# A change to a kernel

A Trainium2 kernel in raw Bass. Each change is traced through the code before it is run; then its result is given, and at the end why.

## The inputs

From the reference program:

~~~python
kernel_name = 'mk_decoder_preln_d1_seqx_r8_3b52e6'
~~~

The reference program's inputs, by name, type and shape:

~~~text
x: float32 [16, 64, 256]
ctx_512: float32 [16, 64, 64]
L0_attn_wq_codes: float32 [256, 2048]
L0_attn_wq_scales: float32 [8, 2048]
L0_attn_bq: float32 [2048]
L0_attn_wk_codes: float32 [256, 2048]
L0_attn_wk_scales: float32 [8, 2048]
L0_attn_bk: float32 [2048]
L0_attn_wv_codes: float32 [256, 2048]
L0_attn_wv_scales: float32 [8, 2048]
L0_attn_bv: float32 [2048]
L0_attn_wo_codes: float32 [2048, 256]
L0_attn_wo_scales: float32 [64, 256]
L0_attn_bo: float32 [256]
L0_xattn_Wq: float32 [2048, 256]
L0_xattn_w_kc_q: float32 [16, 128, 192]
L0_xattn_w_kc_kv: float32 [16, 128, 64]
L0_xattn_W_qr: float32 [16, 192, 64]
L0_xattn_W_kr: float32 [16, 64, 64]
L0_xattn_Wo: float32 [256, 2048]
L0_ffn_Wg: float32 [16, 256]
L0_ffn_W1: float32 [16, 176, 256]
L0_ffn_W3: float32 [16, 176, 256]
L0_ffn_W2: float32 [16, 256, 176]
L0_ffn_Ws1: float32 [352, 256]
L0_ffn_Ws3: float32 [352, 256]
L0_ffn_Ws2: float32 [256, 352]
~~~

## The kernel

This version passes the check below. Parts that the changes do not touch are left out, as marked.

~~~python
from contextlib import ExitStack
import concourse.bass as bass
from concourse import mybir
F = mybir.dt.float32
R = mybir.dt.float32r
ALU = mybir.AluOpType
ACT = mybir.ActivationFunctionType
AX = mybir.AxisListType.X
NT = 8
NH = 16
NU = 18
INV_SQRT_D = 128.0 ** -0.5
NE = 16
NB = 47
NF = NE
# ... lines 16 to 27 left out
BY_TANH = 8
DIRECT = 4
RINGED = (6, 2)
BLOCKS_OF = [min(NF + 4 * t + 3, NB - DIRECT) for t in range(NT)]
# ... lines 32 to 38 stand in the diff
        if s + 2 < NB:
# ... lines 40 to 70 stand in the diff
        ("values", 0, 2), ("outs", 0, 0), ("parts", 0, 2), ("weights_qk", 2, None), ("v", 1, 2),
        ("values", 0, 3), ("norm", 0, (4, 5)), ("v_out", 1, 2), ("parts", 0, 3), ("v", 1, 3), ("v_out", 1, 3),
        ("scales", 2, 1), ("scales", 2, 2), ("outs", 0, 1), ("scores", 1), ("weights_v", 2),
        ("center", 0, (4, 5)), ("context_turn",), ("outs", 0, 2), ("probs", 1), ("qk", 2, 0), ("exp", 1),
        ("qk", 2, 1), ("qk", 2, 2), ("qk", 2, 3), ("turn", 1, 0), ("v", 2, 0), ("turn", 1, 1), ("values", 1, 0),
# ... lines 76 to 116 left out
def middle():
    yield from [
# ... lines 119 to 185 left out
        ("low", 13, 1), ("block_back", 10), ("block_hidden", 12), ("block_turn", 14), ("low", 14, 0),
        ("low", 14, 1), ("block_back", 11), ("block_down", 9), ("low", 15, 0), ("expert", 15), ("fetch", 19),
        ("block_back", 12), ("block_turn", 15), ("block_hidden", 13), ("block_down", 10), ("low", 15, 1),
        ("block_hidden", 14), ("block_down", 11), ("fetch", 20), ("block_down", 12), ("block_back", 13),
        ("block_turn", 16), ("fetch", 21), ("block_hidden", 15), ("block_down", 13), ("block_turn", 17),
# ... lines 191 to 205 stand in the diff
        yield from step
    yield ("finish",)
ORDER = list(stage_order())
# ... lines 209 to 221 left out
    def wait_ge(self, sem, n):
        if n > self.seen.get(sem.name, 0):
            self.eng.wait_ge(sem, n)
            self.seen[sem.name] = n
class Banks:
    def __init__(self, ap, sem):
        self.ap = [ap[:, 512 * b:512 * b + 512] for b in range(8)]
        self.full = [sem(f"bank{b}_full") for b in range(8)]
        self.drained = [sem(f"bank{b}_drained") for b in range(8)]
        self.turn, self.fills, self.slot = [0] * 8, [0] * 8, {}
        self.lent, self.second = {}, {}
    def place(self, b, *name, steps=1):
        self.turn[b] += 1
        self.fills[b] += steps
        self.slot[name] = b, self.turn[b], self.fills[b]
        return self.ap[b], self.turn[b] - 1
# ... lines 238 to 242 left out
    def two(self, *name):
        return self.slot[name][0], self.second[name]
    def of(self, *name):
        return self.ap[self.slot[name][0]]
# ... lines 247 to 249 left out
    def filled(self, *name):
        b, _, n = self.slot[name]
        return self.full[b], n
    def emptied(self, *name):
        b, n, _ = self.slot[name]
        return self.drained[b], n
    def drain(self, *name):
        return self.drained[self.slot[name][0]]
def b3(t2, c):
    return t2.rearrange("p (a c) -> p a c", c=c)
# ... lines 260 to 264 left out
def program(nc, x, codes, scl, woc, wos, bq, bk, bv, bo, tabs, cks, plan, empty, kvc, wqr, wkr, kckv, wot,
            wqx, kcq, wg, w13, w2, ex, out):
    with ExitStack() as ctx:
        def sem(name):
            return ctx.enter_context(nc.semaphore(name))
        def at(name, offset, shape, dt=F):
            return nc.alloc_sbuf_tensor_at(name, shape, dt, offset=offset)
        ofs = [(nc.sbuf_base + 31) // 32 * 32]
# ... lines 273 to 280 left out
        xs = keep("xs", [128, NT, 256])
        yv_at = ofs[0]
        xTh = keep("xTh", [128, 2, 1024], R)
        xTl = keep("xTl", [128, 2, 1024], R)
# ... lines 285 to 298 stand in the diff
        half = keep("half", [128, 1])
        eps = keep("eps", [128, 1])
        rst = keep("rst", [128, 4])
# ... lines 302 to 311 left out
        xh = keep("xh", [128, 4, 256])
        cst = keep("cst", [128, 221])
        bias_rows = [cksb[0:2, :, :].rearrange("p a s -> p (a s)"), cst[0:2, 0:128]]
        MF = ofs[0]
        raw = [at(f"raw{i}", MF + 12288 * i, [128, 3, 2, 512]) for i in range(2)]
# ... lines 317 to 319 left out
        W = at("W", R1, [128, 2, 3, 2048], R)
        Ah = at("Ah", R1, [128, 2, 2, 1536], R)
        Al = at("Al", R1 + 24576, [128, 2, 2, 1536], R)
        R2 = R1 + 49152
        R3 = R2 + 36864
# ... lines 325 to 342 left out
        def corner(k):
            def take(name, shape, dt=F):
                size = 4
                for d in shape[1:]:
                    size *= d
                size = (size + 31) // 32 * 32
                assert spare[2 * k] + size <= spare[2 * k + 1]
                spare[2 * k] += size
                return at(name, spare[2 * k] - size, shape, dt)
# ... lines 352 to 363 left out
        yv = [at(f"yv{i}", yv_at + 4096 * i, [128, 4, 256]) for i in range(4)]
        wo = at("wo", R2, [128, NH, 256], R)
        S2 = R2 + 16384
        sclB = at("sclB", S2, [128, 3, 2, 512])
        wor = at("wor", S2 + 12288, [128, 4, 256])
        wob = at("wob", S2 + 16384, [128, 4, 256])
# ... lines 370 to 391 left out
        PT = [at(f"PT{i}", R3 + 32768 + 2048 * i, [128, 512]) for i in range(2)]
        OTh = [at(f"OTh{i}", R3 + 36864 + 2048 * i, [128, 512], R) for i in range(2)]
        OTl = [at(f"OTl{i}", R3 + 40960 + 2048 * i, [128, 512], R) for i in range(2)]
        qP = [at("qP0", R3, [128, 8, 512]), at("qP1", R2 + 16896, [128, 8, 512])]
        tt = [at(f"tt{i}", R3 + 16384 + 2048 * i, [128, 512]) for i in range(4)]
# ... lines 397 to 405 stand in the diff
            size = 4 * shape[1]
            ring[0] += n * size
            assert ring[0] <= sm_end
# ... lines 409 to 422 left out
        rows_of = nc.dram_tensor("rows_of_experts", (SPARE + 128, ROW), F).ap()
        parts_of = nc.dram_tensor("parts_of_tokens", (4 * 1024, 256), F).ap()
        tri128 = cst[:, 0:128]
        late, thr, list_at, weight_at = cst[:, 128:128 + NL], cst[:, 160:168], cst[:, 168:169], cst[:, 169:170]
        dst_id = cst[:, 173:205].bitcast(i32)
        count16 = cst[:, 205:221]
# ... lines 429 to 440 stand in the diff
        d_ex = [sem(f"expert{i}_in") for i in range(NE)]
        d_scat = [sem(f"tile{t}_out") for t in range(NT)]
# ... lines 443 to 451 stand in the diff
        s_mx, s_exp, s_sum, s_rs = sem("row_max"), sem("exp"), sem("row_sum"), sem("row_inverse")
        s_pb, s_match = sem("probs"), sem("matches")
        s_ot_hi, s_outs, s_x2, s_xb = sem("ot_hi"), sem("outs"), sem("x2"), sem("x_bias")
        s_kvt, s_kv2 = sem("kv_turned"), sem("kv2")
# ... lines 456 to 464 left out
        s_bsl, s_bx_hi, s_bt_hi, s_one = (sem(n) for n in ("bsilu", "bx_hi", "bt_hi", "one"))
        s_sum4 = sem("sum4")
        s_sl, s_sl2, s_gt_hi, s_y = sem("silu"), sem("silu2"), sem("gt_hi"), sem("y")
# ... lines 468 to 478 stand in the diff
            return [b3(t[:, 512 * n:512 * n + 512], 64) for n in range(2)]
        def by_side(t):
            sides = t[:, :].rearrange("p (h a k) -> p a h k", a=2, h=8)
# ... lines 482 to 490 left out
        def tensor_program():
# ... lines 492 to 500 left out
            def take(*name, steps=1):
                b = ring.pop(0)
                ring.append(b)
                free(b)
                return b, ps.place(b, *name, steps=steps)[0]
            def warm(n):
# ... lines 507 to 516 stand in the diff
                g, hq = divmod(c, 4)
                for i in range(4):
                    te.wait_ge(*ps.emptied("xT", 0, 4 * g + i))
                te.wait_ge(*wqk(hq, h))
                for m in range(2):
                    b, ap = take("qk", c, h, m)
                    n = 0
                    for kt in range(2):
                        for xp in (xTh, xTl):
                            mm = pe.matmul(ap, W[:, kt, m, 512 * hq + 128 * h:512 * hq + 128 * h + 128],
                                           xp[:, kt, 512 * g:512 * g + 512], start=(n == 0), stop=(n == 3))
                            n += 1
                    mm.then_inc(ps.full[b], 1)
            def v(c, i):
# ... lines 531 to 536 stand in the diff
                    for xp in (xTh, xTl):
                        mm = pe.matmul(ap, xp[:, kt, 128 * t:128 * t + 128], W[:, kt, 2, 512 * hq:512 * hq + 512],
                                       start=(n == 0), stop=(n == 3))
                        n += 1
                mm.then_inc(ps.full[b], 1)
            def scores(c):
                for h in range(4):
                    for m in range(2):
                        te.wait_ge(*ps.emptied("qk", c, h, m))
# ... lines 546 to 567 left out
            def values(c, i):
# ... lines 569 to 574 left out
                else:
                    two = ring[0:2]
# ... lines 577 to 611 left out
            def bias():
# ... lines 613 to 674 left out
            def quarters(g, q, first):
                k, (n0, n1) = 12 * g + 3 * q, (("lat", g, 2 * q + n) for n in range(2))
                tiles = [rp[(k + i) % 6] for i in range(3)]
                parts = (((n0, 0, 0, 0), (n0, 0, 1, 1), (n1, 1, 2, 1), (n1, 1, 3, 2)) if first else
# ... lines 679 to 830 left out
            def piece(b, o, size):
                return EW[:, weights[b] + o:weights[b] + o + size] if b < NF else EW[:, bass.ds(weights[b] + o, size)]
            def block_hidden(b):
# ... lines 834 to 850 left out
            def block_back(b):
# ... lines 852 to 856 left out
                pe.transpose(ap[:, 128:256], bgg[b % 2][:, 128:256], ident[:, :]).then_inc(ps.full[4 + b % 2], 1)
            def block_down(b):
# ... lines 859 to 866 left out
                pe.matmul(ap[:, 0:256], hi[:, 128:256], piece(b, 2176, 256), start=False,
                          stop=True).then_inc(ps.full[6 + b % 2], 1)
            def direct(k):
                b = NB - DIRECT + k
                ap, free = ps.place(1, "direct", k)
                if k == 0:
                    te.wait_ge(ps.drained[1], free)
# ... lines 874 to 888 stand in the diff
                    "query_weights": query_weights, "rotate": rotate, "latents": latents,
                    "latents_end": latents_end,
# ... lines 891 to 893 left out
                    "block_turn": block_turn, "block_hidden": block_hidden, "block_back": block_back,
                    "block_down": block_down}
            for name, *where in ORDER:
                if name in part:
                    part[name](*where)
# ... lines 899 to 908 stand in the diff
                    sc_.wait_ge(*ps.filled("v", 3 + 4 * (t // 4), 3))
                if s == 2:
                    sc_.wait_ge(*ps.emptied("lat", t // 4, 7))
                act(xTh[:, :, 128 * t:128 * t + 128], b3(ps.of("xT", s, t)[:, 0:256], 128),
                    ACT.Copy).then_inc(s_xT_hi, 1)
            def qk(c, h):
                i = 4 * (c % 4) + h
                sc_.wait_ge(d_cst, 48)
                if c > 0:
                    sc_.wait_ge(*ps.filled("s", c - 1, 1))
                sc_.wait_ge(*ps.filled("qk", c, h, 0))
                act(qT[:, h, :], ps.of("qk", c, h, 0), ACT.Identity,
                    bias=bqs[:, i:i + 1]).then_inc(ps.drain("qk", c, h, 0), 1)
                if h < 3:
                    sc_.wait_ge(*ps.filled("qk", c, h, 1))
                    act(kT[:, h, :], ps.of("qk", c, h, 1), ACT.Identity,
                        bias=bks[:, i:i + 1]).then_inc(ps.drain("qk", c, h, 1), 1)
            def v_out(c, i):
                if i % 2 == 0:
# ... lines 928 to 930 left out
                    act(V[:, i, :], ps.of("v", c, i), ACT.Copy).then_inc(ps.drain("v", c, i), 1)
            def exp(c):
                for n in range(2):
                    sc_.wait_ge(*ps.emptied("s", c, n))
                    part_ = by_bank(sm)[n]
                    act(part_, part_, ACT.Exp, scale=INV_SQRT_D).then_inc(s_exp, 1)
            def turn(c, i):
                sc_.wait_ge(*ps.filled("turn", c, i))
                sc_.wait_ge(s_ptz, 2)
# ... lines 940 to 946 left out
                act(dst[64:128, :, 1:4:2, :], src[64:128], ACT.Copy).then_inc(ps.drain("turn", c, i), 1)
            def parts(c, i):
                sc_.wait_ge(*ps.filled("pv", c, i))
                sc_.wait_ge(s_outs, 4 * c + i - 1)
                for of, src in values_of(c, i):
# ... lines 952 to 957 stand in the diff
                        ACT.Copy).then_inc(ps.drain("kv", q), 1)
            def query_key_blocks():
                sc_.wait_ge(s_wv_pool, 3)
                for pair in range(2):
                    for odd in range(2):
                        sc_.wait_ge(*ps.filled("mb", 2 * pair + odd))
                        act(Mb[:, 2 * pair:2 * pair + 2, odd, :, :].rearrange("p q k c -> p q (k c)"),
                            b3(ps.of("mb", 2 * pair + odd), 256), ACT.Copy).then_inc(ps.drain("mb", 2 * pair + odd), 1)
            def out_blocks():
                for q in range(4):
                    sc_.wait_ge(*ps.filled("fb", q))
                    act(Fb[:, 2 * q:2 * q + 2, :], b3(ps.of("fb", q), 256), ACT.Copy).then_inc(ps.drain("fb", q), 1)
            def query_weights(m):
                for h in (2 * m, 2 * m + 1):
                    sc_.wait_ge(*ps.filled("aw", h))
                    sc_.wait_ge(*ps.filled("v", 7, 3))
                    act(Ah[:, :, :, 96 * h:96 * h + 96],
                        ps.of("aw", h)[:, 0:384].rearrange("p (k a d) -> p k a d", k=2, a=2),
                        ACT.Copy).then_inc(s_aw_hi, 1)
# ... lines 977 to 984 left out
            def cross_exp(t):
                for n in range(2):
                    sc_.wait_ge(*ps.emptied("cs", t, n))
                    part_ = by_side(sm_of(t))[n]
# ... lines 989 to 1005 left out
            def route(n, part):
                if part == 0:
                    some = GROUPS[n][1]
                    sc_.wait_ge(*ps.emptied("lg", n))
                    part_ = work[n > 0].ex_l[:, 0:some, :]
# ... lines 1011 to 1037 left out
            def hidden(t):
                for u in range(2):
# ... lines 1040 to 1042 left out
                    act(sl[t % 2][:, u, :], ps.of("h", t, u)[:, 0:176], ACT.Tanh if t < BY_TANH else ACT.Silu,
                        scale=0.5 if t < BY_TANH else 1.0).then_inc(s_sl, 1)
            def turn_hidden(t):
# ... lines 1046 to 1048 left out
                act(gTh[t % 2][:, :], ps.of("gt", t)[:, 0:384], ACT.Copy).then_inc(s_gt_hi, 1)
            def block_turn(b):
# ... lines 1051 to 1053 left out
                act(xgh[b % 2][:, :], ps.of("bx", b)[:, 0:256], ACT.Copy).then_inc(s_bx_hi, 1)
            def block_hidden(b):
# ... lines 1056 to 1059 left out
            def block_back(b):
# ... lines 1061 to 1063 left out
                act(bth[b % 2][:, :], ps.of("bt", b)[:, 0:256], ACT.Copy).then_inc(s_bt_hi, 1)
            def block_down(b):
                sc_.wait_ge(*ps.filled("by", b))
                if b >= 4:
# ... lines 1068 to 1074 stand in the diff
                    "split2": split2, "copies": copies, "expert_in": expert_in, "expert": expert, "hidden": hidden,
                    "turn_hidden": turn_hidden, "block_turn": block_turn, "block_hidden": block_hidden,
                    "block_back": block_back, "block_down": block_down}
            for name, *where in ORDER:
                if name in part:
                    part[name](*where)
        def vector_program():
            ve = Engine(nc.vector)
            tt_, ts_, red = nc.vector.tensor_tensor, nc.vector.tensor_scalar, nc.vector.tensor_reduce
            copy, stt = nc.vector.tensor_copy, nc.vector.scalar_tensor_tensor
            def norm(s, tiles):
# ... lines 1086 to 1092 stand in the diff
                        ve.wait_ge(*ps.emptied("co", t))
                    nc.vector.bn_stats(bst[:, t % 4, 0:6], xs[:, t, :]).then_inc(s_bn, 1)
# ... lines 1095 to 1100 stand in the diff
                    tt_(bst[:, t % 4, 7:8], bst[:, t % 4, 7:8], eps[:, :], ALU.add).then_inc(s_var, 1)
            def center(s, tiles):
# ... lines 1103 to 1108 stand in the diff
                    elif s > 0:
                        ve.wait_ge(*ps.filled("xT", s - 1, t + 4))
                    if s == 2 and t >= 4:
# ... lines 1112 to 1127 stand in the diff
                else:
                    ve.wait_ge(d_head_scl, 16)
                    part_ = sclB[:, 0:2, :, 256:512]
                nc.vector.stream_shuffle(part_, part_, [0] * 32).then_inc(s_scl, 1)
            def weights_qk(hq, h):
                if hq != 1:
                    return
# ... lines 1135 to 1148 stand in the diff
                    ve.wait_ge(d_cst, 48)
                    if c > 0:
                        ve.wait_ge(*ps.filled("s", c - 1, 1))
                    ve.wait_ge(*ps.filled("qk", c, h, 1))
                    ts_(kT[:, h, :], ps.of("qk", c, h, 1), bks[:, i:i + 1], None,
                        ALU.add).then_inc(ps.drain("qk", c, h, 1), 1)
            def v_out(c, i):
                if i % 2 == 1:
# ... lines 1157 to 1159 left out
                    copy(V[:, i, :], ps.of("v", c, i)).then_inc(ps.drain("v", c, i), 1)
            def less_max(k, to, *name):
                for n in range(2):
# ... lines 1163 to 1167 left out
                    tt_(m3, s3, m.unsqueeze(2).to_broadcast([128, 8, 64]),
                        ALU.subtract).then_inc(ps.drain(*name, n), 1)
            def scores(c):
# ... lines 1171 to 1189 left out
            def parts(c, i):
# ... lines 1191 to 1194 left out
            def bias():
# ... lines 1196 to 1282 left out
            def route(n, part):
                t0, some = GROUPS[n]
                r, a, k, w = 11 * n, slice(0, some), t0, work[n > 0]
                def wide(ap, size):
                    return ap.unsqueeze(2).to_broadcast([128, some, size])
# ... lines 1288 to 1401 left out
            def mix(t):
                for u in range(2):
                    b = ps.of("h", t, u)
                    part_ = sl[t % 2][:, u, :]
# ... lines 1406 to 1414 left out
            def turn_low(t):
                ve.wait_ge(s_gt_hi, t + 1)
                tt_(gTl[t % 2][:, :], ps.of("gt", t)[:, 0:384], f32(gTh[t % 2][:, :]),
                    ALU.subtract).then_inc(ps.drain("gt", t), 1)
            def add_shared(t):
                ve.wait_ge(*ps.filled("y", t))
                tt_(xs[:, t, :], ps.of("y", t)[:, 0:256], xs[:, t, :], ALU.add).then_inc(ps.drain("y", t), 1)
            def block_turn(b):
                ve.wait_ge(s_bx_hi, b + 1)
                tt_(xgl[b % 2][:, :], ps.of("bx", b)[:, 0:256], f32(xgh[b % 2][:, :]),
                    ALU.subtract).then_inc(ps.drain("bx", b), 1)
            def block_hidden(b):
# ... lines 1427 to 1429 left out
                tt_(bgg[b % 2][:, 0:176], bsl[b % 2][:, :], ps.of("bh", b)[:, 176:352],
                    ALU.mult).then_inc(ps.drain("bh", b), 1)
            def block_back(b):
                ve.wait_ge(s_bt_hi, b + 1)
                src, hi = ps.of("bt", b), bth[b % 2]
# ... lines 1435 to 1441 stand in the diff
                    tt_(y4[:, 0:2, :], y4[:, 0:2, :], y4[:, 2:4, :], ALU.add).then_inc(s_sum4, 1)
                elif piece == 1:
                    ve.wait_ge(s_sum4, n + 1)
                    tt_(xs[:, t, :], y4[:, 0, :], xs[:, t, :], ALU.add).then_inc(s_sum4, 1)
                else:
                    ve.wait_ge(s_sum4, n + 2)
                    tt_(xs[:, t, :], y4[:, 1, :], xs[:, t, :], ALU.add).then_inc(s_y, 1)
            def match(k):
# ... lines 1450 to 1452 left out
                if k >= 2:
                    ve.wait_ge(*ps.filled("direct", k - 2))
                ts_(row_token[:, k:k + 1], xg[b % NX][:, 256:257].bitcast(i32), 2, None,
                    ALU.arith_shift_right).then_inc(s_match, 1)
                ve.wait_ge(s_match, 3 * k + 1)
                copy(row_tokenf[:, k:k + 1], row_token[:, k:k + 1]).then_inc(s_match, 1)
                ve.wait_ge(s_match, 3 * k + 2)
# ... lines 1460 to 1467 stand in the diff
                    "cross_norm": cross_norm, "cross_out": cross_out, "pad": pad, "ready": ready, "route": route,
                    "dispatch": dispatch, "table": table, "low": low, "mix": mix, "turn_low": turn_low,
                    "add_shared": add_shared, "block_turn": block_turn,
                    "block_hidden": block_hidden, "block_back": block_back, "total": total}
            for name, *where in ORDER:
                if name in part:
                    part[name](*where)
# ... lines 1475 to 1496 stand in the diff
                    op = tt_(kvu[:, :, a:a + 32], kvr[:, :, b:b + 32],
                             cksb[:, 1, a:a + 32].unsqueeze(1).to_broadcast([128, 16, 32]), ALU.mult)
                op.then_inc(s_kvt, 1)
                po.wait_ge(s_kvt, 1)
                po.wait_ge(s_kvz, 1)
                for q in range(2):
# ... lines 1503 to 1510 stand in the diff
                if hq == 0 and h >= 2:
                    po.wait_ge(d_head, 16)
                po.wait_ge(d_raw[hq % 2][0], 16 * (hq // 2 + 1))
                po.wait_ge(s_scl, 1 if hq == 0 and h < 2 else wide(hq, 0))
                lo, hi = (0, 512) if h is None else (128 * h, 128 * h + 128)
                tt_(W[:, :, 0:2, 512 * hq + lo:512 * hq + hi],
                    raw[hq % 2][:, 0:2, :, lo:hi].rearrange("p m k c -> p k m c"),
                    sclB[:, 0:2, :, lo:hi].rearrange("p m k c -> p k m c"), ALU.mult).then_inc(s_wqk_pool, 1)
            def weights_v(hq):
                if hq < 1:
                    return
                po.wait_ge(d_raw[hq % 2][1], 16 * (hq // 2 + 1))
                po.wait_ge(s_scl, wide(hq, 1))
                tt_(W[:, :, 2:3, 512 * hq:512 * hq + 512], raw[hq % 2][:, 2:3, :, :].rearrange("p m k c -> p k m c"),
                    sclB[:, 2:3, :, :].rearrange("p m k c -> p k m c"),
                    ALU.mult).then_inc(s_wv_pool, 1)
            def weights_wo(hq):
                po.wait_ge(d_wor, 16 * (hq + 1))
                po.wait_ge(s_scl, wide(hq, 2))
                tt_(wo[:, 4 * hq:4 * hq + 4, :], wor[:, :, :], wob[:, :, :], ALU.mult).then_inc(s_wo_pool, 1)
# ... lines 1531 to 1557 left out
            def low(i, part=None):
# ... lines 1559 to 1561 left out
                po.wait_ge(s_ex_hi, i + 1)
                tt_(EW[:, o + 1216:o + 2432], exr[i][:, :], f32(EW[:, o:o + 1216]), ALU.subtract).then_inc(s_ex_pool, 1)
            def scatter(t, of=(0, 1, 2, 3)):
                n = [k for k, (t0, some) in enumerate(GROUPS) if t0 <= t < t0 + some][0]
                po.wait_ge(d_clear, 160)
                po.wait_ge(s_pos, n + 1)
                po.wait_ge(s_meta, 2 * sum(GROUPS[n]))
                po.wait_ge(s_copies, t + 1)
# ... lines 1570 to 1573 left out
            def block_down(b):
                if b >= NB - DIRECT:
                    return
                po.wait_ge(*ps.emptied("by", b))
# ... lines 1578 to 1584 stand in the diff
                if name in part:
                    part[name](*where)
        def sync_program():
            sp = Engine(nc.sync)
            dma = nc.sync.dma_start
            def scales_in(hq, k):
                to, of = ((sclB[0:128:32, 0:2, :, :], scl[hq][:, 0:2, :, :]), (sclB[0:128:32, 2:3, :, :], scl[hq][:, 2:3, :, :]),
# ... lines 1592 to 1621 stand in the diff
                if hq == 2:
                    dma(tab[:, :, :, :], tabs).then_inc(d_tab, 16)
                    dma(rowb[:, :], bo.partition_broadcast(128)).then_inc(d_tab, 16)
            def query_key_blocks():
                sp.wait_ge(*wo_(3))
                sp.wait_ge(*wv(3))
                dma(Mq[:, :, :], wqr).then_inc(d_mw, 16)
                dma(Mk[:, :, :], wkr).then_inc(d_mw, 16)
                sp.wait_ge(s_xb, 1)
                dma(cst[:, :], plan[:, 0:221]).then_inc(d_plan, 16)
            def out_blocks():
                sp.wait_ge(*ps.filled("mb", 3))
                dma(Fk[:, :, :], kckv).then_inc(d_fw, 16)
                dma(Fo[:, :, :], wot).then_inc(d_fw, 16)
                sp.wait_ge(*ps.filled("fb", 3))
                dma(wgr[:, :, :], wg).then_inc(d_fw, 16)
# ... lines 1638 to 1649 left out
            def clear(k):
                if k < 8:
                    part_ = rows_of[2048 * k:2048 * k + 2048, :].rearrange("(p j) c -> p (j c)", p=128)
# ... lines 1653 to 1671 left out
            def fetch(b):
                if b == 0:
                    for t in range(NT):
                        sp.wait_ge(d_scat[t], 64)
                    sp.wait_ge(*ps.filled("xT", 2, 7))
                if b == NX:
                    dma(token7[:, :], plan[:, 221:349]).then_inc(d_plan, 16)
                if b >= NX:
                    sp.wait_ge(d_yb[b % NX], 16 * (b // NX))
                if b < NF:
                    row = CAP * b
                    dma(xg[b % NX][:, :], rows_of[row:row + 128, :]).then_inc(d_xg[b % NX], 16)
                    return
                sp.wait_ge(*ps.emptied("table"))
# ... lines 1686 to 1688 left out
                dma(xg[b % NX][:, :], rows_of[bass.ds(row, 128), :]).then_inc(d_xg[b % NX], 16)
            def results(t):
                last = BLOCKS_OF[t] - 1
                for i in range(max(0, last + 1 - NX), last + 1):
                    sp.wait_ge(d_yb[i % NX], 16 * (i // NX + 1))
                if t < 4:
# ... lines 1695 to 1706 stand in the diff
            def finish():
                sp.wait_ge(d_out, 16 * STORES)
            load_first()
            part = {"load_w": load_w, "query_key_blocks": query_key_blocks, "out_blocks": out_blocks,
# ... lines 1711 to 1826 left out
~~~

## The check

Each version is built for the chip and then run in the instruction-level simulator with its race detector on. The run must end, and the outputs must be finite and agree with the reference within bounds. A version can fail by a data race, a semaphore race, a deadlock, NaN or inf, wrong values, a read of memory that it has not written, or a refusal by the build. The simulator fills memory that was never written with NaN and refuses most reads of bytes that still belong to an earlier tile.

## Change 1, to the kernel above

~~~diff
--- before.py
+++ after.py
@@ -32,7 +32,7 @@
 STORES = 5
 MIDDLE_TO = 16
 def block_order():
-    for s in range(MIDDLE_TO, NB - 1):
+    for s in range(MIDDLE_TO, NB + 2):
         step = []
         if s + AHEAD < NB:
             step += [("fetch", s + AHEAD)]
@@ -40,31 +40,33 @@
             step += [("block_turn", s + 2)]
         if s < NB:
             step += [("block_hidden", s)]
+        if s >= NB - DIRECT + 3:
+            step += [("direct", s - (NB - DIRECT + 3))]
         if 1 <= s <= NB:
             step += [("block_back", s - 1)]
         if s >= 2:
             step += [("block_down", s - 2)]
-        for t in range(NT - 2):
-            if s == BLOCKS_OF[t] + 3:
+        if s == NB + 1:
+            step += [("direct", DIRECT - 1)]
+        for t in range(NT - 1):
+            if s == min(BLOCKS_OF[t] + 3, NB + 1):
                 step += [("results", t)]
             for k in range(3):
                 if t < 6 and s == BLOCKS_OF[t] + 5 + k:
                     step += [("total", t, k)]
                     if k == 2 and t % 2 == 1:
                         step += [("store", t - 1, 2)]
-        for k in range(2):
+        if s == NB - 1:
+            step += [("results", 7)]
+        for k in range(DIRECT):
             if s == NB - DIRECT + k + 1:
                 step += [("match", k)]
         yield step
-    yield [("results", 6), ("results", 7), ("store", 4, 2)]
-    yield [("block_hidden", NB - 1), ("block_back", NB - 2), ("block_down", NB - 3), ("block_back", NB - 1)]
-    yield [("direct", 0), ("match", 2), ("block_down", NB - 2), ("direct", 1), ("match", 3), ("block_down", NB - 1)]
-    yield [("direct", 2), ("direct", 3), ("total", 5, 2)]
-    yield [("planes", 0), ("planes", 1)] + [("total", 6, k) for k in range(3)] + [("add_direct",)]
+    yield [("add_direct",)] + [("total", 6, k) for k in range(3)] + [("total", 7, k) for k in range(3)]
     yield [("store", 6, 1), ("store", 7, 1)]
 def rounds():
     yield from [
-        ("scales", 1, 1), ("weights_v", 1), ("scores", 0), ("load_w", 2), ("qk", 1, 0), ("qk", 1, 1),
+        ("scales", 1, 1), ("weights_v", 1), ("context",), ("scores", 0), ("load_w", 2), ("qk", 1, 0), ("qk", 1, 1),
         ("probs", 0), ("weights_wo", 1), ("exp", 0), ("qk", 1, 2), ("qk", 1, 3), ("turn", 0, 0), ("turn", 0, 1),
         ("v_out", 1, 0), ("scales", 1, 2), ("v", 1, 0), ("values", 0, 0), ("parts", 0, 0), ("turn", 0, 2),
         ("values", 0, 1), ("v", 1, 1), ("parts", 0, 1), ("v_out", 1, 1), ("turn", 0, 3), ("scales", 2, 0),
@@ -191,15 +193,15 @@
         ("block_back", 14),
     ]
 def stage_order():
-    yield from [("norm", 0, (0, 1, 2, 3)), ("scales", 0, 0, 0), ("center", 0, (0, 1, 2, 3)), ("warm", 30)]
-    yield from [("norm_turn", 0, t) for t in range(4)]
-    yield from [("scales", 0, 0, 1)] + [("weights_qk", 0, h) for h in range(4)]
-    yield from [("warm", 8), ("scales", 0, 1), ("weights_v", 0)]
-    yield from [("scales", 0, 2), ("context",), ("weights_wo", 0), ("load_w", 1)]
+    yield from [("warm", 12), ("spread",), ("norm", 0, (0, 1)), ("norm", 0, (2, 3)), ("clean",), ("center", 0, (0,)),
+                ("center", 0, (1,)), ("center", 0, (3,)), ("warm", 6), ("weights_v", 0), ("norm_turn", 0, 0),
+                ("warm", 4), ("norm_turn", 0, 1), ("center", 0, (2,)), ("warm", 4), ("v", 0, 0), ("scales", 0, 0, 0),
+                ("norm_turn", 0, 2), ("norm_turn", 0, 3), ("weights_qk", 0, 0), ("weights_qk", 0, 1), ("v", 0, 1),
+                ("v_out", 0, 0), ("v_out", 0, 1), ("scales", 0, 0, 1), ("v", 0, 2), ("v", 0, 3), ("v_out", 0, 2),
+                ("v_out", 0, 3), ("weights_qk", 0, 2), ("weights_qk", 0, 3), ("scales", 0, 2), ("load_w", 1),
+                ("scales", 1, 0), ("weights_wo", 0)]
     yield from [("qk", 0, h) for h in range(4)]
-    yield from [("scales", 1, 0), ("weights_qk", 1, None)]
-    for i in range(4):
-        yield from [("v", 0, i), ("v_out", 0, i)]
+    yield ("weights_qk", 1, None)
     yield from rounds()
     yield from middle()
     for step in block_order():
@@ -285,14 +287,17 @@
         ident = keep("ident", [128, 128])
         kv_at = ofs[0]
         kv1 = keep("kv1", [128, 16, 128])
+        sclB1 = at("sclB1", kv_at, [128, 2, 2, 512])
         kv2 = keep("kv2", [128, 16, 128])
         tab = keep("tab", [128, 3, 4, 64])
+        sclV = at("sclV", ofs[0], [4, 2, 512])
         sm = keep("sm", [128, 1024])
         sm_end = ofs[0]
         bqs = keep("bqs", [128, NH])
         bks = keep("bks", [128, NH])
         bvs = keep("bvs", [128, NH])
         cksb = keep("cksb", [128, 2, 64])
+        quarter = at("quarter", ofs[0], [4, 128])
         rowb = keep("rowb", [128, 256])
         bv2 = keep("bv2", [128, NH, 2], R)
         bst = keep("bst", [128, 4, 8])
@@ -397,9 +402,9 @@
         rp = [at(f"rp{i}", (R3 + 24576 if i < 3 else R2 - 12288) + 4096 * i, [128, 2, 512]) for i in range(6)]
         PX = at("PX", R3 + 36864, [128, 2, 8, 64])
         CT = at("CT", R3 + 40960, [128, 8, 128])
-        kvr = at("kvr", R3 + 32768, [128, 16, 64])
-        kvt = at("kvt", R3 + 36864, [128, 16, 64])
-        kvu = at("kvu", R3 + 40960, [128, 16, 64])
+        kvr = at("kvr", R2 + 8192, [128, 16, 64])
+        kvt = at("kvt", R2 + 12288, [128, 16, 64])
+        kvu = at("kvu", R3 + 28672, [128, 16, 64])
         assert R3 + 45056 <= nc.sbuf_usable_end
         ring = [kv_at]
         def turn_by_turn(name, n, shape, dt=F):
@@ -429,12 +434,13 @@
         psum = nc.alloc_psum_tensor("psum", [128, 4096], F)
         ps = Banks(psum, sem)
         s_ident, s_half, s_kvz, s_ptz = (sem(n) for n in ("ident", "half", "kv_zero", "pt_zero"))
-        d_x, d_cst, d_kvr = [sem("x0_in"), sem("x1_in")], sem("bias_in"), sem("kv_in")
+        d_x, d_cst, d_kvr = [sem("x01_in"), sem("x23_in"), sem("x47_in")], sem("bias_in"), sem("kv_in")
         d_tab, d_head, d_head_scl = sem("tables_in"), sem("codes0_heads23_in"), sem("scales0_heads23_in")
         s_clean, s_clean_pool = sem("scales_zero"), sem("scales_zero_by_pool")
         d_raw = [[sem(f"codes{i}_qk_in"), sem(f"codes{i}_v_in")] for i in range(2)]
         d_scl = [sem("scales_qk_in"), sem("scales_v_in"), sem("scales_wo_in")]
         s_scl = sem("scales_wide")
+        d_scl1, s_xh_act = sem("scales1_qk_in"), sem("xhat_by_act")
         d_wor = sem("wo_in")
         d_mw, d_fw, d_aw = sem("m_in"), sem("f_in"), [sem("aw0_in"), sem("aw1_in")]
         d_shared, d_plan, d_clear = sem("shared_in"), sem("plan_in"), sem("cleared")
@@ -443,9 +449,8 @@
         d_xg = [sem(f"block{i}_in") for i in range(NX)]
         d_yb = [sem(f"parts{i}_out") for i in range(NX)]
         d_yv = [sem(f"parts_in{i}") for i in range(4)]
-        d_yv7 = [d_yv[3], sem("parts_in7_late")]
         d_out = sem("stored")
-        s_wqk_dve, s_wv_dve = sem("wqk_by_dve"), sem("wv_by_dve")
+        s_wqk_dve = sem("wqk_by_dve")
         s_wqk_pool, s_wv_pool, s_wo_pool = sem("wqk_by_pool"), sem("wv_by_pool"), sem("wo_by_pool")
         s_bn, s_mv, s_var, s_rstd, s_xh, s_xT_hi = (sem(n) for n in ("bn", "mean_var", "var_eps", "rstd", "xhat",
                                                                      "xT_hi"))
@@ -468,11 +473,11 @@
         def wqk(hq, h):
             return (s_wqk_pool, 1 + h) if hq == 0 else (s_wqk_dve, 1) if hq == 1 else (s_wqk_pool, hq + 3)
         def wv(hq):
-            return (s_wv_dve, 1) if hq == 0 else (s_wv_pool, hq)
+            return ps.emptied("scales_v", 1) if hq == 0 else (s_wv_pool, hq)
         def wo_(hq):
             return s_wo_pool, hq + 1
         def wide(hq, k):
-            return 3 * hq + k + 2
+            return 3 * hq + k + 1 if hq > 0 else 3 if k == 2 else 2
         def sm_of(t):
             return sm2 if t in (4, 6) else sm
         def by_bank(t):
@@ -507,10 +512,19 @@
                 te.wait_ge(s_ident, 2)
                 for _ in range(n):
                     pe.transpose(ps.ap[7][:, 0:128], ident[:, :], ident[:, :])
+            def spread():
+                te.wait_ge(s_clean, 3)
+                te.wait_ge(d_scl[1], 16)
+                for kt in range(2):
+                    b, ap = take("scales_v", kt)
+                    pe.matmul(ap, quarter[:, :], sclV[:, kt, :], start=True, stop=True).then_inc(ps.full[b], 1)
             def norm_turn(s, t):
                 b, ap = take("xT", s, t)
                 te.wait_ge(s_ident, 2)
-                te.wait_ge(s_xh, 8 * s + t + 1)
+                if s == 0 and t in (1, 3):
+                    te.wait_ge(s_xh_act, t + 1)
+                else:
+                    te.wait_ge(s_xh, 8 * s + t + 1)
                 pe.transpose(ap[:, 0:128], xh[:, t % 4, 0:128], ident[:, :])
                 pe.transpose(ap[:, 128:256], xh[:, t % 4, 128:256], ident[:, :]).then_inc(ps.full[b], 1)
             def qk(c, h):
@@ -531,6 +545,7 @@
                 g, hq = divmod(c, 4)
                 t = 4 * g + i
                 te.wait_ge(*wv(hq))
+                te.wait_ge(*ps.emptied("xT", 0, t))
                 b, ap = take("v", c, i)
                 n = 0
                 for kt in range(2):
@@ -874,15 +889,8 @@
                 te.wait_ge(s_match, 3 * k + 3)
                 te.wait_ge(*ps.emptied("by", b))
                 pe.matmul(ap[:, 0:256], match_[k % 2][:, :], yb[b % 4][:, :], start=(k == 0),
-                          stop=False).then_inc(ps.full[1], 1)
-            def planes(piece):
-                te.wait_ge(d_yv7[piece], 16 * (2 - piece))
-                for k in (2 * piece, 2 * piece + 1):
-                    mm = pe.matmul(ps.ap[1][:, 0:256], ident[:, :], yv[3][:, k, :], start=False, stop=(k == 3))
-                if piece == 1:
-                    ps.place(1, "planes")
-                    mm.then_inc(ps.full[1], 1)
-            part = {"direct": direct, "planes": planes, "warm": warm, "norm_turn": norm_turn, "qk": qk, "v": v, "scores": scores, "turn": turn,
+                          stop=(k == DIRECT - 1)).then_inc(ps.full[1], 1)
+            part = {"direct": direct, "warm": warm, "spread": spread, "norm_turn": norm_turn, "qk": qk, "v": v, "scores": scores, "turn": turn,
                     "values": values, "outs": outs, "context_turn": context_turn, "bias": bias,
                     "bias_row": bias_row,
                     "query_key_blocks": query_key_blocks, "out_blocks": out_blocks,
@@ -899,10 +907,19 @@
         def scalar_program():
             sc_ = Engine(nc.scalar)
             act = nc.scalar.activation
+            nc.scalar.dma_start(sclV[:, :, :], scl[0][:, 2, :, :]).then_inc(d_scl[1], 16)
             sc_.wait_ge(s_clean, 1)
             nc.scalar.dma_start(sclB[0:128:32, 0:2, :, 0:256], scl[0][:, 0:2, :, 0:256]).then_inc(d_scl[0], 16)
             for dst, src in ((bqs[:, :], bq), (bks[:, :], bk), (bvs[:, :], bv)):
                 nc.scalar.dma_start(dst, src).then_inc(d_cst, 16)
+            def center(s, tiles):
+                for t in tiles:
+                    if s > 0 or t not in (1, 3):
+                        continue
+                    sc_.wait_ge(s_rstd, t + 1)
+                    act(xh[:, t, :], xs[:, t, :], ACT.Identity, bias=bst[:, t, 0:1]).then_inc(s_xh_act, 1)
+                    sc_.wait_ge(s_xh_act, t)
+                    act(xh[:, t, :], xh[:, t, :], ACT.Copy, scale=rst[:, t:t + 1]).then_inc(s_xh_act, 1)
             def norm_turn(s, t):
                 sc_.wait_ge(*ps.filled("xT", s, t))
                 if s == 1:
@@ -952,6 +969,7 @@
                     op = act(by_batch(OTh[i % 2][:, :])[of], src, ACT.Copy)
                 op.then_inc(s_ot_hi, 1)
             def context_turn():
+                sc_.wait_ge(s_wqk_dve, 1)
                 for q in range(4):
                     sc_.wait_ge(*ps.filled("kv", q))
                     act(kv1[:, 4 * q:4 * q + 4, :], b3(ps.of("kv", q), 128),
@@ -1068,7 +1086,7 @@
                     sc_.wait_ge(d_yb[(b - 4) % NX], 16 * ((b - 4) // NX + 1))
                 act(yb[b % 4][:, :], ps.of("by", b)[:, 0:256], ACT.Copy,
                     scale=xg[b % NX][:, 257:258]).then_inc(ps.drain("by", b), 1)
-            part = {"norm_turn": norm_turn, "qk": qk, "v_out": v_out, "exp": exp, "turn": turn, "parts": parts,
+            part = {"center": center, "norm_turn": norm_turn, "qk": qk, "v_out": v_out, "exp": exp, "turn": turn, "parts": parts,
                     "context_turn": context_turn, "query_key_blocks": query_key_blocks, "out_blocks": out_blocks,
                     "query_weights": query_weights, "latents_end": latents_end, "cross_exp": cross_exp,
                     "cross_turn": cross_turn, "cross_values": cross_values, "route": route, "split13": split13,
@@ -1086,7 +1104,7 @@
                 k = 8 * s + 1
                 for t in tiles:
                     if s == 0:
-                        ve.wait_ge(d_x[t // 4], 16)
+                        ve.wait_ge(d_x[min(t // 2, 2)], 16)
                     elif s == 1:
                         ve.wait_ge(s_x2, t + 1)
                     else:
@@ -1095,6 +1113,13 @@
                 for t in tiles:
                     ve.wait_ge(s_bn, k + t)
                     nc.vector.bn_aggr(bst[:, t % 4, 6:8], bst[:, t % 4, 0:6]).then_inc(s_mv, 1)
+                if s == 0 and tiles[0] < 4:
+                    t, two = tiles[0], slice(tiles[0], tiles[0] + 2)
+                    ve.wait_ge(s_mv, k + t + 1)
+                    ts_(bst[:, t + 1, 0:1], bst[:, t + 1, 6:7], -1.0, None, ALU.mult)
+                    ve.wait_ge(s_half, 2)
+                    tt_(bst[:, two, 7], bst[:, two, 7], eps[:, :].to_broadcast([128, 2]), ALU.add).then_inc(s_var, 2)
+                    return
                 for t in tiles:
                     ve.wait_ge(s_mv, k + t)
                     ve.wait_ge(s_half, 2)
@@ -1103,6 +1128,8 @@
                 k = 8 * s + 1
                 for t in tiles:
                     i = t % 4
+                    if s == 0 and t in (1, 3):
+                        continue
                     ve.wait_ge(s_rstd, k + t)
                     if t >= 4:
                         ve.wait_ge(*ps.filled("xT", s, t - 4))
@@ -1112,16 +1139,22 @@
                         ve.wait_ge(s_copies, t - 3)
                     stt(out=xh[:, i, :], in0=xs[:, t, :], scalar=bst[:, i, 6:7],
                         in1=rst[:, i:i + 1].to_broadcast([128, 256]), op0=ALU.subtract,
-                        op1=ALU.mult).then_inc(s_xh, 1)
+                        op1=ALU.mult).then_inc(s_xh, 2 if s == 0 and t in (0, 2) else 1)
             def norm_turn(s, t):
                 ve.wait_ge(s_xT_hi, 8 * s + t + 1)
                 tt_(xTl[:, :, 128 * t:128 * t + 128], b3(ps.of("xT", s, t)[:, 0:256], 128),
                     f32(xTh[:, :, 128 * t:128 * t + 128]), ALU.subtract).then_inc(ps.drain("xT", s, t), 1)
             nc.vector.memset(sclB[:, 0:2, :, 0:256], 0.0).then_inc(s_clean, 1)
+            nc.vector.memset(sclB1[:, 0:1, :, :], 0.0).then_inc(s_clean, 1)
+            ve.wait_ge(s_ident, 2)
+            copy(b3(quarter[:, :], 32), ident[0:4, 0:4].unsqueeze(2).to_broadcast([4, 4, 32])).then_inc(s_clean, 1)
             def scales(hq, k, piece=None):
                 part_ = (sclB[:, 0:2, :, :], sclB[:, 2:3, :, :], wob[:, :, :])[k]
-                if piece is None:
-                    ve.wait_ge(d_scl[k], 16 * (hq + 1))
+                if (hq, k) == (1, 0):
+                    ve.wait_ge(d_scl1, 16)
+                    part_ = sclB1[:, :, :, :]
+                elif piece is None:
+                    ve.wait_ge(d_scl[k], 16 * (hq + (k > 0)))
                 elif piece == 0:
                     ve.wait_ge(d_scl[0], 16)
                     part_ = sclB[:, 0:2, :, 0:256]
@@ -1135,14 +1168,15 @@
                 ve.wait_ge(d_raw[hq][0], 16)
                 ve.wait_ge(s_scl, wide(hq, 0))
                 tt_(W[:, :, 0:2, 512:1024], raw[1][:, 0:2, :, :].rearrange("p m k c -> p k m c"),
-                    sclB[:, 0:2, :, :].rearrange("p m k c -> p k m c"), ALU.mult).then_inc(s_wqk_dve, 1)
+                    sclB1[:, :, :, :].rearrange("p m k c -> p k m c"), ALU.mult).then_inc(s_wqk_dve, 1)
             def weights_v(hq):
                 if hq > 0:
                     return
                 ve.wait_ge(d_raw[0][1], 16)
-                ve.wait_ge(s_scl, wide(0, 1))
-                tt_(W[:, :, 2:3, 0:512], raw[0][:, 2:3, :, :].rearrange("p m k c -> p k m c"),
-                    sclB[:, 2:3, :, :].rearrange("p m k c -> p k m c"), ALU.mult).then_inc(s_wv_dve, 1)
+                for kt in range(2):
+                    ve.wait_ge(*ps.filled("scales_v", kt))
+                    tt_(W[:, kt, 2, 0:512], raw[0][:, 2, kt, :], ps.of("scales_v", kt),
+                        ALU.mult).then_inc(ps.drain("scales_v", kt), 1)
             def qk(c, h):
                 if h == 3:
                     i = 4 * (c % 4) + h
@@ -1435,7 +1469,7 @@
                 tt_(btl[b % 2][:, :], src[:, 0:128], f32(hi[:, 0:128]), ALU.subtract)
                 tt_(hi[64:128, 128:256], src[0:64, 128:256], f32(hi[0:64, 128:256]), ALU.subtract).then_inc(ps.drain("bt", b), 1)
             def total(t, piece):
-                y4, n = yv[t % 4], 2 * t
+                y4, n = yv[t % 4], 2 * t + (t >= 6)
                 if piece == 0:
                     ve.wait_ge(*ps.emptied("y", t))
                     ve.wait_ge(d_yv[t % 4], 16 * (t // 4 + 1))
@@ -1460,8 +1494,8 @@
                 ts_(match_[k % 2][:, :], token7[:, :], row_tokenf[:, k:k + 1], None, ALU.is_equal).then_inc(s_match, 1)
             def add_direct():
                 ve.wait_ge(*ps.emptied("y", 7))
-                ve.wait_ge(*ps.filled("planes"))
-                tt_(xs[:, 7, :], ps.ap[1][:, 0:256], xs[:, 7, :], ALU.add).then_inc(s_y, 1)
+                ve.wait_ge(*ps.filled("direct", DIRECT - 1))
+                tt_(xs[:, 7, :], ps.ap[1][:, 0:256], xs[:, 7, :], ALU.add).then_inc(s_sum4, 1)
             part = {"match": match, "add_direct": add_direct, "norm": norm, "center": center, "norm_turn": norm_turn, "scales": scales, "weights_qk": weights_qk,
                     "weights_v": weights_v, "qk": qk, "v_out": v_out, "scores": scores, "probs": probs, "parts": parts, "bias": bias, "bias_row": bias_row, "rows": rows,
                     "query_weights": query_weights, "rotate": rotate, "gate": gate, "cross_scores": cross_scores,
@@ -1475,22 +1509,31 @@
         def gpsimd_program():
             po = Engine(nc.gpsimd)
             tt_ = nc.gpsimd.tensor_tensor
-            nc.gpsimd.memset(sclB[:, 0:2, :, 256:512], 0.0).then_inc(s_clean_pool, 1)
             nc.gpsimd.memset(ident[:, :], 0.0).then_inc(s_ident, 1)
             po.wait_ge(s_ident, 1)
             nc.gpsimd.affine_select(out=ident[:, :], in_=ident[:, :], compare_op=ALU.not_equal, fill=1.0, base=0,
                                     pattern=[[-1, 128]], channel_multiplier=1).then_inc(s_ident, 1)
-            nc.gpsimd.memset(sclB[:, 2:3, :, :], 0.0).then_inc(s_clean_pool, 1)
-            nc.gpsimd.memset(wob[:, :, :], 0.0).then_inc(s_clean_pool, 1)
+            nc.gpsimd.memset(sclB[:, 0:2, :, 256:512], 0.0).then_inc(s_clean_pool, 1)
             nc.gpsimd.memset(half[:, :], -0.5).then_inc(s_half, 1)
             nc.gpsimd.memset(eps[:, :], 1e-5).then_inc(s_half, 1)
-            nc.gpsimd.memset(kv2[:, :, :], 0.0).then_inc(s_kvz, 1)
+            nc.gpsimd.memset(wob[:, :, :], 0.0).then_inc(s_clean_pool, 1)
+            nc.gpsimd.memset(sclB1[:, 1:2, :, :], 0.0).then_inc(s_clean_pool, 1)
+            def clean():
+                nc.gpsimd.memset(sclB[:, 2:3, :, :], 0.0).then_inc(s_clean_pool, 1)
+                for i in range(2):
+                    nc.gpsimd.memset(PT[i][:, :], 0.0).then_inc(s_ptz, 1)
             def norm(s, tiles):
                 po.wait_ge(s_half, 1)
+                if s == 0 and tiles[0] < 4:
+                    two = slice(tiles[0], tiles[0] + 2)
+                    po.wait_ge(s_var, tiles[0] + 2)
+                    tt_(rst[:, two], bst[:, two, 7], half[:, :].to_broadcast([128, 2]), ALU.pow).then_inc(s_rstd, 2)
+                    return
                 for t in tiles:
                     po.wait_ge(s_var, 8 * s + t + 1)
                     tt_(rst[:, t % 4:t % 4 + 1], bst[:, t % 4, 7:8], half[:, :], ALU.pow).then_inc(s_rstd, 1)
             def context():
+                nc.gpsimd.memset(kv2[:, :, :], 0.0).then_inc(s_kvz, 1)
                 po.wait_ge(d_kvr, 32)
                 tt_(kvt[:, :, :], kvr[:, :, :], cksb[:, 0, :].unsqueeze(1).to_broadcast([128, 16, 64]), ALU.mult)
                 for a, b in ((0, 32), (32, 0)):
@@ -1503,8 +1546,6 @@
                     lo, hi = 64 * q, 64 * q + 64
                     tt_(kv2[lo:hi, :, lo:hi], kvt[lo:hi, :, :], kvu[lo:hi, :, :], ALU.add).then_inc(s_kv2, 1)
                     po.wait_ge(s_kv2, q + 1)
-                for i in range(2):
-                    nc.gpsimd.memset(PT[i][:, :], 0.0).then_inc(s_ptz, 1)
             def weights_qk(hq, h):
                 if hq == 1:
                     return
@@ -1578,7 +1619,7 @@
                 to = bass.IndirectOffsetOnAxis(ap=xg[b % NX][:, 256:257].bitcast(i32), axis=0)
                 nc.gpsimd.indirect_dma_start(out=parts_of, out_offset=to, in_=yb[b % 4][:, :],
                                              in_offset=None, bounds_check=4 * 1024 - 1, oob_is_err=False).then_inc(d_yb[b % NX], 16)
-            part = {"norm": norm, "context": context, "weights_qk": weights_qk, "weights_v": weights_v,
+            part = {"clean": clean, "norm": norm, "context": context, "weights_qk": weights_qk, "weights_v": weights_v,
                     "weights_wo": weights_wo, "bias_row": bias_row, "rotate": rotate, "split13": split13, "split2": split2,
                     "low": low, "scatter": scatter, "block_down": block_down}
             for name, *where in ORDER:
@@ -1592,30 +1633,35 @@
                           (wob[0:128:32, :, :], wos[hq]))[k]
                 dma(to, of).then_inc(d_scl[k], 16)
             def load_first():
-                dma(xs[:, 0:4, :], x[:, 0:4, :]).then_inc(d_x[0], 16)
-                dma(raw[0][:, 0:2, :, 0:256], codes[0][:, 0:2, :, 0:256]).then_inc(d_raw[0][0], 16)
+                for n in range(2):
+                    dma(xs[:, 2 * n:2 * n + 2, :], x[:, 2 * n:2 * n + 2, :]).then_inc(d_x[n], 16)
+                dma(raw[0][:, 2:3, :, :], codes[0][:, 2:3, :, :]).then_inc(d_raw[0][1], 16)
                 sp.wait_ge(s_clean_pool, 1)
                 dma(sclB[0:128:32, 0:2, :, 256:512], scl[0][:, 0:2, :, 256:512]).then_inc(d_head_scl, 16)
+                dma(raw[0][:, 0:2, :, 0:256], codes[0][:, 0:2, :, 0:256]).then_inc(d_raw[0][0], 16)
                 dma(raw[0][:, 0:2, :, 256:512], codes[0][:, 0:2, :, 256:512]).then_inc(d_head, 16)
                 sp.wait_ge(s_clean_pool, 3)
-                scales_in(0, 1)
-                dma(raw[0][:, 2:3, :, :], codes[0][:, 2:3, :, :]).then_inc(d_raw[0][1], 16)
+                sp.wait_ge(s_clean, 2)
                 scales_in(0, 2)
-                dma(wor[:, :, :], woc[0]).then_inc(d_wor, 16)
+                dma(sclB1[0:128:32, :, :, :], scl[1][:, 0:2, :, :]).then_inc(d_scl1, 16)
             def load_w(hq):
                 if hq >= 2:
                     sp.wait_ge(*wv(hq - 2))
                 dma(raw[hq % 2][:, 0:2, :, :], codes[hq][:, 0:2, :, :]).then_inc(d_raw[hq % 2][0], 16)
                 if hq == 1:
+                    dma(wor[:, :, :], woc[0]).then_inc(d_wor, 16)
+                dma(raw[hq % 2][:, 2:3, :, :], codes[hq][:, 2:3, :, :]).then_inc(d_raw[hq % 2][1], 16)
+                if hq == 1:
+                    sp.wait_ge(s_clean_pool, 4)
+                    scales_in(1, 1)
                     dma(kvr[:, :, :], kvc).then_inc(d_kvr, 16)
                     dma(cksb[:, :, :], cks).then_inc(d_kvr, 16)
-                dma(raw[hq % 2][:, 2:3, :, :], codes[hq][:, 2:3, :, :]).then_inc(d_raw[hq % 2][1], 16)
-                if hq == 1:
-                    dma(xs[:, 4:8, :], x[:, 4:8, :]).then_inc(d_x[1], 16)
-                sp.wait_ge(*wqk(hq - 1, 3))
-                scales_in(hq, 0)
-                sp.wait_ge(*wv(hq - 1))
-                scales_in(hq, 1)
+                    dma(xs[:, 4:8, :], x[:, 4:8, :]).then_inc(d_x[2], 16)
+                else:
+                    sp.wait_ge(*wqk(hq - 1, 3))
+                    scales_in(hq, 0)
+                    sp.wait_ge(*wv(hq - 1))
+                    scales_in(hq, 1)
                 sp.wait_ge(*wo_(hq - 1))
                 scales_in(hq, 2)
                 dma(wor[:, :, :], woc[hq]).then_inc(d_wor, 16)
@@ -1695,12 +1741,8 @@
                     sp.wait_ge(*ps.filled("y", 7))
                 else:
                     sp.wait_ge(s_y, t - 3)
-                planes = parts_of[512 * t:512 * t + 512, :].rearrange("(p k) c -> p k c", k=4)
-                if t < 7:
-                    dma(yv[t % 4][:, :, :], planes).then_inc(d_yv[t % 4], 16)
-                    return
-                for n in range(2):
-                    dma(yv[3][:, 2 * n:2 * n + 2, :], planes[:, 2 * n:2 * n + 2, :]).then_inc(d_yv7[n], 16)
+                dma(yv[t % 4][:, :, :], parts_of[512 * t:512 * t + 512, :].rearrange("(p k) c -> p k c", k=4)
+                    ).then_inc(d_yv[t % 4], 16)
             def store(t, n):
                 sp.wait_ge(s_y, t + n)
                 dma(out[:, t:t + n, :], xs[:, t:t + n, :]).then_inc(d_out, 16)
~~~

### Trace

1. Hunks in order.
- `block_order` runs s = 16..48 and emits `direct`, `results` and `match` inside the loop; `planes` is gone.
- `stage_order` has a new head, and `context` moves into `rounds`.
- New aliases: `sclB1` on `kv1`, `sclV` on `sm`, `quarter` on `rowb`; `kvr`/`kvt`/`kvu` move.
- `d_x` has three entries; `d_scl1` and `s_xh_act` are new; `d_yv7` and `s_wv_dve` go; `wv` and `wide` are recounted.
- PE: new `spread` and `norm_turn` waits; `v` waits for xT; `direct` stops at k = 3.
- ACT: `sclV` load, `center` for tiles 1 and 3, a wait in `context_turn`.
- DVE: paired `norm`, `s_xh` steps of 2, `quarter` copy, `scales`, PSUM `weights_v`, `total`, `add_direct`.
- Pool: memset order, `clean`, paired `pow`, `kv2` memset in `context`.
- SP: `load_first`, `load_w` and `results` rewritten.

2. Does the tail keep its order? NB = 47, DIRECT = 4. `direct` 0, 1, 2 come at s = 46, 47, 48, and `direct` 3 ends s = 48. They need `by` of blocks 43 to 46, made at s = 45 to 48, and block 46's `block_down` precedes `direct` 3. `match` k comes at s = 44..47. Match 2 waits for direct 0 and match 3 for direct 1, neither of which needs the later match. The order has no cycle.

3. Results and stores: `BLOCKS_OF` is 19, 23, 27, 31, 35, 39, 43, 43. `results` 5 is at s = 42, `results` 6 and 7 at s = 46. `total` 5 is at s = 44..46, then `store` (4, 2). There are five stores, as `STORES` says. `results` 7 waits `s_y` >= 4, which is after `total` 3 has read `yv[3]`. `total` 7 waits `d_yv[3]` >= 32, and that slot has two loads.

4. `s_sum4`: six tiles give 12, and `add_direct` gives 13. Tile 6 has n = 13, makes 14 in piece 0, waits 14, makes 15, waits 15. Tile 7 has n = 15 and runs 16, 17. Its wait for 16 also covers `add_direct`'s write of `xs[:, 7, :]`. The count agrees.

5. Paired norm: for t = 0 and 2, `s_mv` must be 2 and 4. `s_var` steps to 2 and 4, matching Pool's `tiles[0] + 2`, and `s_rstd` steps the same way. Is the negated mean in `bst[:, t + 1, 0:1]` visible to ACT? The `ts_` has no increment of its own; the following `tt_` raises `s_var`. The Trainium skill calls the VectorE queue strict FIFO and describes a drain after each op, so the `tt_` completes later. ACT gets it through Pool's `s_rstd` >= t + 1.

6. `s_xh_act` runs 1, 2 for tile 1 and 3, 4 for tile 3; the internal waits are 1 and 3, the PE waits 2 and 4. `s_xh` goes to 2 and 4 by tiles 0 and 2, and PE waits 1 and 3; tiles 4 on need 5 on. A later `bn_stats` of tile 5 overwrites the bias that ACT read, but the DVE's `norm_turn(0, 1)` has waited for `s_xT_hi` >= 2, which ACT raises after its `center`. Ordered.

7. `spread`: `quarter` is [4, 128] with quarter[k, p] = 1 where p // 32 = k, and `sclV` is [4, 2, 512], so each product fills one [128, 512] bank. `s_clean` >= 3 covers the `quarter` copy. `weights_v` has one PSUM input, which is legal. `rowb` is loaded in `load_w(2)` after `emptied("scales_v", 1)`, thus after PE read `quarter`. `sm` is written by the DVE only after it has itself waited for both `scales_v` fills. These aliases close.

8. `sclB1`: its memsets are covered by `s_clean` >= 2 and `s_clean_pool` >= 3 before its DMA. It has its own `d_scl1`, and `kv1` is written only after `s_wqk_dve` >= 1. `s_scl` order is (0,0,0) = 1, (0,0,1) = 2, (0,2) = 3, (1,0) = 4, (1,1) = 5, as `wide` gives. `load_w(2)` overwrites `raw[0]` after `wo_(0)`, which Pool raises after all four `weights_qk(0, h)`.

9. `kvr` and `kvt` lie in `wo` heads 8 to 15, which Pool writes only in later `weights_wo`. `kvu` lies at R3+28672; lines 370 to 391, which may name its other owners, are left out, so that stays open.

10. `d_scl[1]`: who can raise it, and who waits? First, `nc.scalar.dma_start(sclV...).then_inc(d_scl[1], 16)` from ACT. Second, `scales_in(1, 1)` from SP in `load_w(1)`. PE waits `te.wait_ge(d_scl[1], 16)`; the DVE waits 32 for `scales(1, 1)`. The 32 needs both loads, so it is safe.

11. Is the second load ordered after the first has landed, or after PE's wait? SP's waits before it are `s_clean_pool` 1, 3, 4 and `s_clean` 2. `s_clean_pool` 4 comes from Pool's `clean`, after both paired norms, hence after `s_var` 4. That rests on `d_x[0]`, `d_x[1]`, `s_half` and the DVE's early memsets and copy. None of these depends on `sclV` or on `spread`; the DVE meets `filled("scales_v", ...)` only in `weights_v`, after what Pool needs.
The old form put `scales_in(1, 1)` behind `sp.wait_ge(*wv(hq - 1))`; the branch `if hq == 1:` removes that wait.

12. Consequence: 16 can be reached with increments of the SP load, or a mix of both. The Trainium skill warns that two DMAs in flight on one semaphore let a wait pass before the first has fully landed, and that DMA completion is not ordered across queues. PE could then read `sclV` unfilled. In likely timing `sclV` lands first, as it is issued at the very start, so values would be right; the missing order is still there. Separate semaphores elsewhere (`d_head_scl`, `d_scl1`) keep their waits clear of this; `d_scl[1]` does not.

13. Remaining: `d_scl[0]` gives 16 then 32, and the second follows `wqk(1, 3)` and `wo_(0)`. `d_scl[2]` and `d_wor` each follow `wo_(hq - 1)`. The `warm` calls write bank 7 while four banks at most have been taken; the ring's first order is left out.

14. Weighing: counts and aliases elsewhere hold in the printed lines. The one fault that survives is the wait of 16 on `d_scl[1]`, which two unordered DMAs can meet. It is present on every schedule as a missing order, though values would probably come out right. The forecast is a semaphore race; the main doubt is whether the detector reports it when `sclV` lands early.

Verdict before the run: it fails with a semaphore race (chance of passing: 36 in 100).

### Result

The version failed with a semaphore race.

~~~text
SemaphoreRace: SP (I-9558) increments semaphore 135:scales_v_in from 16 to 32 and is not ordered after PE (I-242)'s wait for it >= 16, which can be met by Activation (I-5954) (incremented it to 16) and also by this update: on hardware the wait may pass after either.
~~~

## Trying a fix

Steps 10 to 12 found it: on `scales_v_in`, PE's wait for 16 is met by the Activation load or by SP's unordered `scales_in(1, 1)`, which goes from 16 to 32. `sclV` needs its own semaphore; the DVE's counts for k = 1 then drop by 16, keeping SP's early load.

~~~diff
--- before.py
+++ after.py
@@ -442,4 +442,5 @@
         s_scl = sem("scales_wide")
         d_scl1, s_xh_act = sem("scales1_qk_in"), sem("xhat_by_act")
+        d_sclV = sem("scales0_v_in")
         d_wor = sem("wo_in")
         d_mw, d_fw, d_aw = sem("m_in"), sem("f_in"), [sem("aw0_in"), sem("aw1_in")]
@@ -515,5 +516,5 @@
             def spread():
                 te.wait_ge(s_clean, 3)
-                te.wait_ge(d_scl[1], 16)
+                te.wait_ge(d_sclV, 16)
                 for kt in range(2):
                     b, ap = take("scales_v", kt)
@@ -908,5 +909,5 @@
             sc_ = Engine(nc.scalar)
             act = nc.scalar.activation
-            nc.scalar.dma_start(sclV[:, :, :], scl[0][:, 2, :, :]).then_inc(d_scl[1], 16)
+            nc.scalar.dma_start(sclV[:, :, :], scl[0][:, 2, :, :]).then_inc(d_sclV, 16)
             sc_.wait_ge(s_clean, 1)
             nc.scalar.dma_start(sclB[0:128:32, 0:2, :, 0:256], scl[0][:, 0:2, :, 0:256]).then_inc(d_scl[0], 16)
@@ -1155,5 +1156,5 @@
                     part_ = sclB1[:, :, :, :]
                 elif piece is None:
-                    ve.wait_ge(d_scl[k], 16 * (hq + (k > 0)))
+                    ve.wait_ge(d_scl[k], 16 * (hq + (k > 1)))
                 elif piece == 0:
                     ve.wait_ge(d_scl[0], 16)
~~~

Only the Activation load can now meet PE's wait. On `d_scl[1]` the loads for hq = 1, 2, 3 meet waits of 16, 32, 48, and each later load follows `wv(hq - 1)`, hence the earlier wait. The counts for k = 0 and k = 2 stay. One more semaphore is needed, likely within the 256 on the core, of which some are reserved. The main risk is a second fault hidden behind the first, such as the owners of the bytes at `kvu`, which step 9 left open. Chance of passing: 77 in 100.

The patched version passed the check.

The run confirms that the split semaphore and the lowered counts build and pass together; it was not run on a chip. The patch cures the fault, since one load alone now feeds PE's wait. It adds no ordering and gives up no overlap, only one more semaphore. That it is "likely within the 256" was a guess at left-out lines, and the build bears it out.

## Why change 1 failed

The deciding rule, from the DMA page of the Trainium skill, is that a wait for one DMA's count can pass early while another DMA in flight shares its semaphore. For such a wait, an increment that it did not count is safe only when ordered after that wait or after the increments it counted. Before the change `sp.wait_ge(*wv(hq - 1))` gave that order through `s_wv_dve`, which the DVE raised after its own wait for the first load.

The missing order could give wrong values on a chip (not run). Both loads touch 4 partitions, so on HWDGE k is at most 4 and each posts at least 12 at once. Together that is at least 24, above 16 before any data lands. PE could read unfilled `sclV`, though Activation's load, issued first, likely lands in time.

The trace in hindsight. Steps 10 and 11 decided it, and both hold. The result settles the doubt of step 14: the detector reports the missing order. Step 12's view that values would likely be right is a guess about timing, and no run shows it. Step 9 leaves `kvu` to left-out lines, though the printed `rp` line puts `rp1` on the same bytes, and step 13 leaves the ring order to them; step 7's claim on `sm` also rests partly on left-out lines of `scores`. The patched version keeps those lines and passes, so they raise nothing in the simulator.

To carry over. When a change moves one of a semaphore's loads or drops a wait before a later one, check that the later load can be issued only after each wait for the earlier count has passed, or after the loads which that wait counts have landed. Otherwise give the loads separate semaphores.
